# Loading the first half of the input in two transfers, with the first layer-norm statistics started per pair of sequences

A Trainium2 kernel in raw Bass, reviewed for correctness before it was run.

## The reference

~~~python
import numpy as np
import jax
import jax.numpy as jnp
def _softmax(x, axis=-1):
    return jax.nn.softmax(x, axis=axis)
def _gelu(x):
    return jax.nn.gelu(x, approximate=True)
def _silu(x):
    return jax.nn.silu(x)
def _sigmoid(x):
    return jax.nn.sigmoid(x)
def _layernorm(x, axis=-1, eps=1e-05):
    m = jnp.mean(x, axis=axis, keepdims=True)
    v = jnp.var(x, axis=axis, keepdims=True)
    return (x - m) / jnp.sqrt(v + eps)
def _scatter_add(tgt, idx, src, axis=0):
    return tgt.at[idx].add(src)
def _segment_sum(src, seg, n):
    return jax.ops.segment_sum(src, seg, n)
kernel_name = 'mk_adaln_ffn_d1_seqx_r8_489a11'
def setup_inputs(seed: int=0):
    np.random.seed(seed)
    _w = jnp.asarray
    def _rec_inputs():
        import jax
        import jax.numpy as jnp
        _rk = jax.random.key(seed)
        x = 7.22e-05 + 1 * jax.random.normal(jax.random.fold_in(_rk, 1), (8, 128, 256), jnp.float32)
        _lenS = 128 - jax.random.randint(jax.random.fold_in(_rk, 7), (8,), 0, max(1, 128 // 4) + 1, jnp.int32)
        _lenS2 = 128 - jax.random.randint(jax.random.fold_in(_rk, 8), (8,), 0, max(1, 128 // 4) + 1, jnp.int32)
        cond_2048 = 0.0061147 + 1.02565 * jax.random.normal(jax.random.fold_in(_rk, 11), (8, 256), jnp.float32)
        return (x, cond_2048)
    x, cond_2048 = _rec_inputs()
    def _L0_cond_setup():
        import jax, jax.numpy as jnp
        import numpy as np
        DIM = 256
        H = 16
        DH = 128
        INNER = H * DH
        MLP = 4 * DIM
        B, T = (2, 256)
        EPS = 1e-06
        def _ln(x):
            mu = jnp.mean(x, axis=-1, keepdims=True)
            var = jnp.var(x, axis=-1, keepdims=True)
            return (x - mu) * jax.lax.rsqrt(var + EPS)
        key = jax.random.key(seed)
        ks = jax.random.split(key, 12)
        s = 0.02
        return {'x': jax.random.normal(ks[0], (B, T, DIM), jnp.float32), 'timestep_embed': jax.random.normal(ks[1], (B, DIM), jnp.float32), 'ada_w': jax.random.normal(ks[2], (DIM, 6 * DIM), jnp.float32) * s, 'ada_b': jnp.zeros((6 * DIM,), jnp.float32), 'qkv_w': jax.random.normal(ks[3], (DIM, 3 * INNER), jnp.float32) * s, 'qkv_b': jnp.zeros((3 * INNER,), jnp.float32), 'out_w': jax.random.normal(ks[4], (INNER, DIM), jnp.float32) * s, 'out_b': jnp.zeros((DIM,), jnp.float32), 'ffn_w1': jax.random.normal(ks[5], (DIM, MLP), jnp.float32) * s, 'ffn_b1': jnp.zeros((MLP,), jnp.float32), 'ffn_w2': jax.random.normal(ks[6], (MLP, DIM), jnp.float32) * s, 'ffn_b2': jnp.zeros((DIM,), jnp.float32)}
    _L0_cond_all = _L0_cond_setup()
    _L0_cond_in = {k: v for k, v in _L0_cond_all.items() if k in ('ada_w', 'ada_b', 'qkv_w', 'qkv_b', 'out_w', 'out_b', 'ffn_w1', 'ffn_b1', 'ffn_w2', 'ffn_b2')}
    del _L0_cond_all
    def _L0_ffn_setup():
        import jax, jax.numpy as jnp
        import numpy as np
        DIM = 256
        HIDDEN = 1024
        GROUP = 64
        def _ternary_weight(w, group_size):
            wb = w.astype(jnp.bfloat16)
            wg = wb.reshape(-1, group_size)
            scale = jnp.clip(jnp.mean(jnp.abs(wg), axis=-1, keepdims=True), 1e-08, None)
            q = jnp.clip(jnp.round(wg / scale), -1.0, 1.0)
            qs = (q * scale).reshape(w.shape).astype(w.dtype)
            return w + jax.lax.stop_gradient(qs - w)
        def _rms_norm(x):
            eps = jnp.asarray(jnp.finfo(x.dtype).eps, x.dtype)
            ms = jnp.mean(jnp.square(x), axis=-1, keepdims=True)
            return x * jax.lax.rsqrt(ms + eps)
        key = jax.random.key(seed)
        k_x, k_fc, k_proj = jax.random.split(key, 3)
        x = jax.random.normal(k_x, (4, 512, DIM), dtype=jnp.float32)
        W_fc = jax.random.normal(k_fc, (HIDDEN, DIM), dtype=jnp.float32) / np.sqrt(DIM)
        W_proj = jax.random.normal(k_proj, (DIM, HIDDEN), dtype=jnp.float32) / np.sqrt(HIDDEN)
        return {'x': x, 'W_fc': W_fc, 'W_proj': W_proj}
    _L0_ffn_all = _L0_ffn_setup()
    _L0_ffn_in = {k: v for k, v in _L0_ffn_all.items() if k in ('W_fc', 'W_proj')}
    del _L0_ffn_all
    return {'x': x, 'cond_2048': cond_2048, 'L0_cond_ada_w': _L0_cond_in['ada_w'], 'L0_cond_ada_b': _L0_cond_in['ada_b'], 'L0_cond_qkv_w': _L0_cond_in['qkv_w'], 'L0_cond_qkv_b': _L0_cond_in['qkv_b'], 'L0_cond_out_w': _L0_cond_in['out_w'], 'L0_cond_out_b': _L0_cond_in['out_b'], 'L0_cond_ffn_w1': _L0_cond_in['ffn_w1'], 'L0_cond_ffn_b1': _L0_cond_in['ffn_b1'], 'L0_cond_ffn_w2': _L0_cond_in['ffn_w2'], 'L0_cond_ffn_b2': _L0_cond_in['ffn_b2'], 'L0_ffn_W_fc': _L0_ffn_in['W_fc'], 'L0_ffn_W_proj': _L0_ffn_in['W_proj']}
def reference(x, cond_2048, L0_cond_ada_w, L0_cond_ada_b, L0_cond_qkv_w, L0_cond_qkv_b, L0_cond_out_w, L0_cond_out_b, L0_cond_ffn_w1, L0_cond_ffn_b1, L0_cond_ffn_w2, L0_cond_ffn_b2, L0_ffn_W_fc, L0_ffn_W_proj):
    import jax
    import jax.numpy as jnp
    def _L0_cond_ref(x, timestep_embed, ada_w, ada_b, qkv_w, qkv_b, out_w, out_b, ffn_w1, ffn_b1, ffn_w2, ffn_b2):
        import jax, jax.numpy as jnp
        import numpy as np
        DIM = 256
        H = 16
        DH = 128
        INNER = H * DH
        MLP = 4 * DIM
        B, T = (2, 256)
        EPS = 1e-06
        def _ln(x):
            mu = jnp.mean(x, axis=-1, keepdims=True)
            var = jnp.var(x, axis=-1, keepdims=True)
            return (x - mu) * jax.lax.rsqrt(var + EPS)
        Bc, Tc, D = x.shape
        ada = (timestep_embed @ ada_w + ada_b)[:, None, :]
        shift1, scale1, gate1, shift2, scale2, gate2 = jnp.split(ada, 6, axis=-1)
        x1 = _ln(x) * (1.0 + scale1) + shift1
        qkv = (x1 @ qkv_w + qkv_b).reshape(Bc, Tc, 3, H, DH)
        q, k, v = (qkv[:, :, 0], qkv[:, :, 1], qkv[:, :, 2])
        scale = DH ** (-0.5)
        attn = jnp.einsum('bthd,bshd->bhts', q, k) * scale
        attn = jax.nn.softmax(attn, axis=-1)
        attn_out = jnp.einsum('bhts,bshd->bthd', attn, v).reshape(Bc, Tc, INNER)
        attn_out = attn_out @ out_w + out_b
        x = x + gate1 * attn_out
        x2 = _ln(x) * (1.0 + scale2) + shift2
        h = jax.nn.gelu(x2 @ ffn_w1 + ffn_b1, approximate=False)
        x = x + gate2 * (h @ ffn_w2 + ffn_b2)
        return x
    def _L0_ffn_ref(x, W_fc, W_proj):
        import jax, jax.numpy as jnp
        import numpy as np
        DIM = 256
        HIDDEN = 1024
        GROUP = 64
        def _ternary_weight(w, group_size):
            wb = w.astype(jnp.bfloat16)
            wg = wb.reshape(-1, group_size)
            scale = jnp.clip(jnp.mean(jnp.abs(wg), axis=-1, keepdims=True), 1e-08, None)
            q = jnp.clip(jnp.round(wg / scale), -1.0, 1.0)
            qs = (q * scale).reshape(w.shape).astype(w.dtype)
            return w + jax.lax.stop_gradient(qs - w)
        def _rms_norm(x):
            eps = jnp.asarray(jnp.finfo(x.dtype).eps, x.dtype)
            ms = jnp.mean(jnp.square(x), axis=-1, keepdims=True)
            return x * jax.lax.rsqrt(ms + eps)
        w1 = _ternary_weight(W_fc, GROUP)
        h = jnp.einsum('bsd,hd->bsh', x, w1)
        h = jnp.square(jax.nn.relu(h))
        hn = _rms_norm(h)
        w2 = _ternary_weight(W_proj, GROUP)
        return jnp.einsum('bsh,dh->bsd', hn, w2)
    x = x + _L0_ffn_ref(_L0_cond_ref(x, cond_2048, L0_cond_ada_w, L0_cond_ada_b, L0_cond_qkv_w, L0_cond_qkv_b, L0_cond_out_w, L0_cond_out_b, L0_cond_ffn_w1, L0_cond_ffn_b1, L0_cond_ffn_w2, L0_cond_ffn_b2), L0_ffn_W_fc, L0_ffn_W_proj)
    return x
_drawn_inputs = setup_inputs
def setup_inputs(seed=0):
    import zlib
    import numpy as np
    out = dict(_drawn_inputs(seed))
    spreads = {'L0_cond_ada_b': (0.0, 0.8),
     'L0_cond_qkv_b': (0.0, 0.8),
     'L0_cond_out_b': (0.0, 0.8),
     'L0_cond_ffn_b1': (0.0, 0.8),
     'L0_cond_ffn_b2': (0.0, 0.8)}
    factors = {'cond_2048': 5.949,
     'L0_cond_ada_w': 5.724,
     'L0_cond_qkv_w': 8.0,
     'L0_cond_out_w': 8.0,
     'L0_cond_ffn_w1': 8.0,
     'L0_cond_ffn_w2': 8.0}
    for name, (base, spread) in spreads.items():
        noise = np.random.default_rng([zlib.crc32(name.encode()), seed]).standard_normal(out[name].shape)
        drawn = base * np.exp(spread * noise) if base else spread * noise
        out[name] = jnp.asarray(drawn.astype(out[name].dtype))
    for name, factor in factors.items():
        out[name] = (out[name] * factor).astype(out[name].dtype)
    return out
~~~

## The kernel before

This version passed the check below.

Parts that the change does not touch are left out, as marked.

~~~python
from contextlib import ExitStack
import concourse.bass as bass
from concourse import mybir
F32 = mybir.dt.float32
F32R = mybir.dt.float32r
BF16 = mybir.dt.bfloat16
ALU = mybir.AluOpType
ACT = mybir.ActivationFunctionType
AX = mybir.AxisListType
P = 128
B = 8
D = 256
KD = D // P
H = 16
HG = 4
NG = H // HG
SQ = 4
NQ = B // SQ
TQ = SQ * P
HID = 1024
NC = HID // P
UG = NQ * HG
NU = NG * UG
GROUP = 64
SCALE = float(P) ** -0.5
LN_EPS = 1e-6
RMS_EPS = 2.0 ** -23
CLIP = 172 * 2.0 ** -34
HALF_UP = 257.0 / 512.0
SHIFT1, SCALE1, GATE1, SHIFT2, SCALE2, GATE2 = (KD * n for n in range(6))
NA = 6 * KD
QB, KB, VB = NA, NA + H, NA + 2 * H
OB = NA + 3 * H
F1B = OB + KD
F2B = F1B + NC
NBIAS = F2B + KD
BQ, BK, BV, BS, BO, BY = 0, 1, 2, 3, 4, 6
def adaln_block(nc, x, cond, ada_w, ada_b, qkv_w, qkv_b, out_w, out_b, ffn_w1, ffn_b1, ffn_w2, ffn_b2,
                w_fc, w_proj, out):
    ctx = ExitStack()
    with ctx:
        def sb(name, shape, dt=F32):
            return ctx.enter_context(nc.sbuf_tensor(name, shape, dt))
        def sem(name):
            return ctx.enter_context(nc.semaphore(name))
        xt = sb("xt", [P, B, D])
        xr = sb("xr", [P, B, D])
        yT = sb("yT", [P, KD, B * P])
# ... lines 49 to 80 left out
        PIECE = 2 * D
        NS = 2 * PIECE // GROUP
# ... lines 83 to 123 left out
        bank = [ctx.enter_context(nc.psum_tensor(f"bank{n}", [P, TQ], F32)) for n in range(BO)]
        pv_pair = ctx.enter_context(nc.psum_tensor("pv_pair", [P, 2 * TQ], F32))
        bank += [pv_pair[:, 0:TQ], pv_pair[:, TQ:2 * TQ]]
        bank += [ctx.enter_context(nc.psum_tensor(f"bank{n}", [P, TQ], F32)) for n in range(BY, 8)]
        pv_main, pv_rest = (pv_pair[:, :].rearrange("p (s x t) -> p s x t", s=SQ, x=2)[:, :, n, :] for n in range(2))
        cond_in, arow_in, bias_in, ada1_in, ada2_in = (
            sem(n) for n in ("cond_in", "arow_in", "bias_in", "ada1_in", "ada2_in"))
        x_in = [sem(f"x{n}_in") for n in range(NQ)]
        wqk_in, wv_in, wo_in, tern_in = sem("wqk_in"), sem("wv_in"), sem("wo_in"), sem("tern_in")
        w1_in, w2_in, out_done_dma = sem("w1_in"), sem("w2_in"), sem("out_stored")
        zeroed, ident_set, half_set = sem("zeroed"), sem("ident_set"), sem("half_set")
        small_t, small_cp = sem("small_t"), sem("small_cp")
        ada_mm, ada_ready, ada_sum = sem("ada_mm"), sem("ada_ready"), sem("ada_sum")
        st_done, mv_done, ve_done, rstd_done, xn_done, xt_done = (
            sem(n) for n in ("st_done", "mv_done", "ve_done", "rstd_done", "xn_done", "xt_done"))
        mod_a, mod_d, xs_hi, xs_lo = sem("mod_a"), sem("mod_d"), sem("xs_hi"), sem("xs_lo")
        wqk_h, wqk_l, wv_h, wv_l, wo_h, wo_l = (
            sem(n) for n in ("wqk_h", "wqk_l", "wv_h", "wv_l", "wo_h", "wo_l"))
        w1_h, w1_l, w2_h, w2_l = (sem(n) for n in ("w1_h", "w1_l", "w2_h", "w2_l"))
        q_mm, k_mm, s_mm, t_mm, v_mm, pv_mm, out_mm = (
            sem(n) for n in ("q_mm", "k_mm", "s_mm", "t_mm", "v_mm", "pv_mm", "out_mm"))
        q_h, k_h, exp_done, p_h, o_h, v_h = (sem(n) for n in ("q_h", "k_h", "exp_done", "p_h", "o_h", "v_h"))
        o_main = sem("o_main")
        max_done, nb_done, rinv_done, q_l, k_l, p_l, o_l, v_l, y_acc = (
            sem(n) for n in ("max_done", "nb_done", "rinv_done", "q_l", "k_l", "p_l", "o_l", "v_l", "y_acc"))
        norm_done = sem("norm_done")
        t_cast, t_summed, t_scaled, t_thrd, t_cmp, t_q, t_done = (
            sem(n) for n in ("t_cast", "t_summed", "t_scaled", "t_thrd", "t_cmp", "t_q", "t_done"))
        gated, gt_mm, xr_done, xrt_mm, xrT_done = (
            sem(n) for n in ("gated", "gt_mm", "xr_done", "xrt_mm", "xrT_done"))
        f1_mm, gelu_done, h_h, h_l, f2_mm, f2_gated, x3_done = (
            sem(n) for n in ("f1_mm", "gelu_done", "h_h", "h_l", "f2_mm", "f2_gated", "x3_done"))
        wt_mm, w1T_done, w2T_done = sem("wt_mm"), sem("w1T_done"), sem("w2T_done")
        relu_done, scaled, last_done = sem("relu_done"), sem("scaled"), sem("last_done")
        z_mm, r_done, r_h, r_l, sq_done, sq_sum, sum_h, sum_l, sum_mm, y3_mm, fin = (
            sem(n) for n in ("z_mm", "r_done", "r_h", "r_l", "sq_done", "sq_sum", "sum_h", "sum_l", "sum_mm", "y3_mm", "fin"))
        ones_set, ms_done, rms_done = sem("ones_set"), sem("ms_done"), sem("rms_done")
        block = ctx.enter_context(nc.Block())
        qkv_v = qkv_w.rearrange("(k p) (s g n) -> g s p k n", p=P, s=3, g=NG)
        out_v = out_w.rearrange("(g a p) d -> g p a d", g=NG, a=HG)
        w2_v = ffn_w2.rearrange("(n c p) d -> n p c d", n=2, p=P)
        fc_v = w_fc.rearrange("(g n p) d -> g p n d", g=NG, p=P)
        proj_v = w_proj.rearrange("(m p) (g c) -> g p m c", p=P, g=NG)
        V_AT = {1: (4, 5), 2: (6, 7), 5: (0, 1), 6: (2, 3)}
        W1_AT = {4: (0, 1), 5: (2,), 6: (3,)}
        W2_AT = {2: 0, 3: 1, 6: 2, 7: 3}
        Y3 = (2, 3, 4, 5, 7, 2, 3, 6)
        V_FIRST = (BV, BO, BO + 1, BY)
        def v_count(G, j, n):
            return UG * G + SQ + 2 * {1: 0, 2: 1, 5: 2, 6: 3}[j] + n + 1
        def group_units(G, js, last=False):
            for j in js:
                g, jj = (G, j) if j < UG else (G + 1, j - UG)
                vs = V_AT.get(jj, ())
                if last and jj in (5, 6):
                    vs = ()
                yield g, jj, vs, not (last and jj == UG - 1)
        def cols(quad, s=None):
            return slice(quad * TQ, (quad + 1) * TQ) if s is None else slice((quad * SQ + s) * P, (quad * SQ + s + 1) * P)
        def head_output(i):
            return (q_hi, q_lo) if isinstance(i, int) and i == NU - 2 else (o_hi, o_lo)
        def hidden(quad, c):
            if quad == 1:
                return v_hi[:, c, :], v_lo[:, c, :]
            if c < 4:
                return tuple(t[:, c, :] for t in w1_chunks)
            return tuple(t[:, c % 2, :] for t in (wv_chunks if c < 6 else wo_chunks))
        @block.sync
        def _(sp):
            sp.dma_start(xt[:, 0:SQ, :], x[0:SQ].rearrange("b t d -> t b d")).then_inc(x_in[0], 16)
            sp.dma_start(crow, cond).then_inc(cond_in, 16)
            sp.dma_start(arow, ada_b.rearrange("(n p) -> n p", p=P)).then_inc(arow_in, 16)
            sp.dma_start(ada_w1, ada_w[:, 0:2 * D].rearrange("(k p) n -> p k n", p=P)).then_inc(ada1_in, 16)
            sp.dma_start(xt[:, SQ:B, :], x[SQ:B].rearrange("b t d -> t b d")).then_inc(x_in[1], 16)
            for s in range(2):
                sp.dma_start(raw_qk[:, s * KD:(s + 1) * KD, :], qkv_v[0, s]).then_inc(wqk_in, 16)
            sp.dma_start(raw_v[:, :, :], qkv_v[0, 2]).then_inc(wv_in, 16)
            for src, at, n in ((qkv_b, QB, 3 * H), (out_b, OB, KD), (ffn_b1, F1B, NC), (ffn_b2, F2B, KD)):
                sp.dma_start(brow[at - NA:at - NA + n, :], src.rearrange("(n p) -> n p", p=P)).then_inc(bias_in, 16)
            sp.dma_start(ada_w2, ada_w[:, 2 * D:6 * D].rearrange("(k p) n -> p k n", p=P)).then_inc(ada2_in, 16)
            sp.dma_start(raw_o[:, :, :], out_v[0]).then_inc(wo_in, 16)
            sp.dma_start(raw_w2[:, :].rearrange("p (c d) -> p c d", c=NC // 2), w2_v[0]).then_inc(w2_in, 16)
            sp.dma_start(t_raw[:, 0, :].rearrange("p (n d) -> p n d", n=2), fc_v[0]).then_inc(tern_in, 16)
            sp.dma_start(t_raw[:, 1, :].rearrange("p (m c) -> p m c", m=2), proj_v[0]).then_inc(tern_in, 16)
            with sp.Fori(0, NG - 1) as G:
                sp.wait_ge(wv_l, KD * G + KD)
                sp.nop(nofuse=True)
                sp.dma_start(raw_v[:, :, :], qkv_v[bass.ds(G + 1, 1), 2].rearrange("a p k n -> p (a k) n")).then_inc(wv_in, 16)
                sp.wait_ge(wqk_l, HG * G + HG)
                sp.nop(nofuse=True)
                for s in range(2):
                    sp.dma_start(raw_qk[:, s * KD:(s + 1) * KD, :],
                                 qkv_v[bass.ds(G + 1, 1), s].rearrange("a p k n -> p (a k) n")).then_inc(wqk_in, 16)
                sp.wait_ge(wo_l, 2 * G + 2)
                sp.nop(nofuse=True)
                sp.dma_start(raw_o[:, :, :], out_v[bass.ds(G + 1, 1)].rearrange("g p a d -> p (g a) d")).then_inc(wo_in, 16)
                sp.wait_ge(t_cast, G + 1)
                sp.nop(nofuse=True)
                sp.dma_start(t_raw[:, 0, :].rearrange("p (n d) -> p n d", n=2),
                             fc_v[bass.ds(G + 1, 1)].rearrange("g p n d -> p (g n) d")).then_inc(tern_in, 16)
                sp.dma_start(t_raw[:, 1, :].rearrange("p (m c) -> p m c", m=2),
                             proj_v[bass.ds(G + 1, 1)].rearrange("g p m c -> p (g m) c")).then_inc(tern_in, 16)
            sp.wait_ge(wqk_l, HG * NG)
            sp.dma_start(raw_w1.rearrange("p (k n) -> p k n", k=KD), ffn_w1.rearrange("(k p) n -> p k n", p=P)).then_inc(w1_in, 16)
            sp.wait_ge(w2_l, 2)
            sp.dma_start(raw_w2[:, :].rearrange("p (c d) -> p c d", c=NC // 2), w2_v[1]).then_inc(w2_in, 16)
            for b in range(B):
                if b < B - 1:
                    sp.wait_ge(fin, b + 1)
                else:
                    sp.wait_ge(last_done, 1)
                sp.dma_start(out[b], xr[:, b, :]).then_inc(out_done_dma, 16)
            sp.wait_ge(out_done_dma, 16 * B)
        @block.gpsimd
        def _(pool):
            nc.gpsimd.memset(ident[:, :], 0.0).then_inc(zeroed, 1)
            nc.gpsimd.memset(neg_half[:, :], -0.5).then_inc(half_set, 1)
            pool.wait_ge(zeroed, 1)
            nc.gpsimd.affine_select(out=ident[:, :], in_=ident[:, :], compare_op=ALU.not_equal, fill=1.0,
                                    base=0, pattern=[[-1, P]], channel_multiplier=1).then_inc(ident_set, 1)
            def lo_part(lo, raw, hi, hi_sem, count, lo_sem):
                pool.wait_ge(hi_sem, count)
                nc.gpsimd.tensor_tensor(lo, raw, hi.bitcast(F32), ALU.subtract).then_inc(lo_sem, 1)
            def wv_lo_part(k, count):
                lo_part(wv_lo[:, k, :], raw_v[:, k, :], wv_hi[:, k, :], wv_h, count, wv_l)
            def wqk_lo_part(a, count):
                s = slice(a * P, (a + 1) * P)
                lo_part(wqk_lo[:, :, s], raw_qk[:, :, s], wqk_hi[:, :, s], wqk_h, count, wqk_l)
            def wo_lo_part(n, count):
                s = slice(2 * n, 2 * n + 2)
                lo_part(wo_lo[:, s, :], raw_o[:, s, :], wo_hi[:, s, :], wo_h, count, wo_l)
            def w1_lo_part(n):
                s = slice(n * TQ, (n + 1) * TQ)
                lo_part(w1_lo[:, s], raw_w1[:, s], w1_hi[:, s], w1_h, n + 1, w1_l)
            def w2_lo_part(n):
                s, r = slice(n * TQ, (n + 1) * TQ), slice(n % 2 * TQ, (n % 2 + 1) * TQ)
                lo_part(w2_lo[:, s], raw_w2[:, r], w2_hi[:, s], w2_h, n + 1, w2_l)
# ... lines 261 to 332 left out
            for quad in range(NQ):
                for c in range(1, NC - quad):
# ... lines 335 to 337 left out
                    nc.gpsimd.tensor_tensor(h2_sum[:, quad, :], h2_sum[:, quad, :], h2[:, c % 2, :], ALU.add).then_inc(sq_sum, 1)
                    if quad and c == 1:
                        row_scale(0)
            row_scale(1)
            pool.wait_ge(scaled, 1)
            nc.gpsimd.tensor_tensor(xr[:, B - 1, :], h2[:, 1, 0:D], xt[:, B - 1, :], ALU.add).then_inc(last_done, 1)
        @block.scalar
        def _(act):
# ... lines 346 to 393 left out
            def unit(G, j, vs, more, last=False):
                i = UG * G + j
                if not (isinstance(i, int) and i == 0):
                    p_hi_part(i - 1)
                act.wait_ge(nb_done, i + 1)
# ... lines 399 to 425 left out
                else:
                    if j == 2:
                        act.wait_ge(tern_in, 32 * NG)
                        nc.scalar.activation(t_bf[:, :], t_raw[:, :, :].rearrange("p a b -> p (a b)"), ACT.Copy).then_inc(t_cast, 1)
                    if j in W2_AT and j != UG - 1:
                        w2_hi_part(W2_AT[j])
                    for n in W1_AT.get(j, ()):
# ... lines 433 to 435 left out
                if vs:
                    v_hi_part(vs[0], v_count(G, j, 0))
                if last and j == UG - 1:
                    copy_xrT(0, bank[0:2])
                    act.wait_ge(half_set, 1)
                    nc.scalar.activation(scratch[:, :], neg_half[:, :], ACT.Gelu)
                if not (isinstance(i, int) and i == 0):
                    o_hi_part(*before(G, j))
                if last and j == UG - 1:
                    p_hi_part(i)
                if vs:
# ... lines 447 to 478 left out
                act.wait_ge(f1_mm, n + 1)
                if n >= 2:
                    act.wait_ge(h_l, n - 1)
                nc.scalar.activation(hbuf[:, n % 2, :], bank[n % 2][:, :], ACT.Gelu,
                                     bias=bias[:, F1B + c:F1B + c + 1]).then_inc(gelu_done, 1)
                act.wait_ge(gelu_done, n + 1)
                hi_part(v_hi[:, c, :], hbuf[:, n % 2, :], h_h)
            def x3_hi(quad):
                for k in range(KD):
                    act.wait_ge(x3_done, KD * quad + k + 1)
                    hi_part(x_hi[:, k, cols(quad)], xfull[:, k, :], xs_hi)
            for c in range(NC):
                ffn1_gelu(0, c)
            modulate(3, SHIFT2, SCALE2, bank[BO:BO + 2])
            copy_xrT(1, bank[2:4])
            act.wait_ge(half_set, 1)
            nc.scalar.activation(ones[:, :], neg_half[:, 0:2], ACT.Copy, scale=-2.0).then_inc(ones_set, 1)
            for c in range(NC):
                ffn1_gelu(1, c)
                if c == 4:
                    x3_hi(0)
            def relu_of(quad, c):
                n = NC * quad + c
                act.wait_ge(z_mm, n + 1)
                if n >= 2:
                    act.wait_ge(r_done, n - 1)
                nc.scalar.activation(relu[:, n % 2, :], bank[n % 2][:, :], ACT.Relu).then_inc(relu_done, 1)
            def ternary_hidden(quad, c):
                n = NC * quad + c
                act.wait_ge(r_done, n + 1)
                hi_part(hidden(quad, c)[0], hbuf[:, n % 2, :], r_h)
                if c:
                    if c > 2:
                        act.wait_ge(sq_sum, (NC - 1) * quad + c - 2)
                    elif quad:
                        act.wait_ge(sq_sum, (NC - 1) * quad)
                    dst = h2[:, c % 2, :]
                else:
                    dst = h2_sum[:, quad, :]
                nc.scalar.activation(dst, hbuf[:, n % 2, :], ACT.Square).then_inc(sq_done, 1)
            def sum_hi(quad):
                act.wait_ge(sq_sum, (NC - 1) * (quad + 1))
                hi_part(h2_hi[quad][:, :], h2_sum[:, quad, :], sum_h)
            relu_of(0, 0)
            for c in range(NC):
                if c + 1 < NC:
                    relu_of(0, c + 1)
                ternary_hidden(0, c)
            x3_hi(1)
            sum_hi(0)
            relu_of(1, 0)
            for c in range(NC):
                if c + 1 < NC:
                    relu_of(1, c + 1)
                ternary_hidden(1, c)
            sum_hi(1)
            act.wait_ge(y3_mm, B)
            act.wait_ge(rms_done, 2)
            nc.scalar.activation(h2[:, 1, 0:D], bank[Y3[B - 1]][:, 0:D], ACT.Copy, scale=rms[:, B - 1:B]).then_inc(scaled, 1)
        @block.vector
        def _(dve):
            nc.vector.memset(yT[:, :, :], 0.0).then_inc(y_acc, 1)
            dve.wait_ge(ident_set, 1)
            nc.vector.tensor_copy(ident_bf[:, :], ident[:, :]).then_inc(ident_set, 1)
            def stats_of(e, src):
                quad = e % NQ
                for s in range(SQ):
                    m = nc.vector.bn_stats(stats[:, e * SQ + s, :], src[:, quad * SQ + s, :])
                m.then_inc(st_done, 1)
                dve.wait_ge(st_done, e + 1)
                for s in range(SQ):
                    m = nc.vector.bn_aggr(mv[:, e * SQ + s, :], stats[:, e * SQ + s, :])
                m.then_inc(mv_done, 1)
            def normalise(e, src):
                quad = e % NQ
                dve.wait_ge(mv_done, e + 1)
                dve.wait_ge(rstd_done, e + 1)
                if e:
                    dve.wait_ge(xt_done, e)
                if e == NQ:
                    dve.wait_ge(w1_l, 4)
                xn_e = xn if e < NQ else xn2
                for s in range(SQ):
                    n = e * SQ + s
                    m = nc.vector.tensor_scalar(xn_e[:, s, :], src[:, quad * SQ + s, :], mv[:, n, 0:1], rstd[:, n:n + 1],
                                                ALU.subtract, ALU.mult)
                m.then_inc(xn_done, 1)
            def modulate(e, shift, scale, src):
                quad = e % NQ
                dve.wait_ge(xt_done, e + 1)
                dve.wait_ge(ada_ready, 1 if e < NQ else 2)
                if e:
                    dve.wait_ge(xs_lo, KD * e)
                for s in range(SQ):
                    b = quad * SQ + s
                    m = nc.vector.tensor_scalar(xfull[:, 1, s * P:(s + 1) * P], src[1][:, s * P:(s + 1) * P],
                                                ada[:, scale + 1, b:b + 1], ada[:, shift + 1, b:b + 1], ALU.mult, ALU.add)
                m.then_inc(mod_d, 1)
                dve.wait_ge(mod_d, e + 1)
                split_lo(quad, KD * e)
            def split_lo(quad, count):
                for k in range(KD):
                    dve.wait_ge(xs_hi, count + k + 1)
                    nc.vector.tensor_tensor(x_lo[:, k, cols(quad)], xfull[:, k, :], x_hi[:, k, cols(quad)].bitcast(F32),
                                            ALU.subtract).then_inc(xs_lo, 1)
            def biased_lo(lo, psum, at, hi, ready, count, lo_sem):
                dve.wait_ge(ready, count)
                nc.vector.scalar_tensor_tensor(out=lo[:, :], in0=psum[:, :], scalar=bias[:, bass.ds(at, 1)],
                                               in1=hi[:, :].bitcast(F32), op0=ALU.add, op1=ALU.subtract).then_inc(lo_sem, 1)
            def plain_lo(lo, psum, hi, ready, count, lo_sem):
                dve.wait_ge(ready, count)
                nc.vector.tensor_tensor(lo, psum, hi.bitcast(F32), ALU.subtract).then_inc(lo_sem, 1)
            def v_lo_part(b, count, src=BV):
                plain_lo(v_lo[:, b, :], bank[src][:, :], v_hi[:, b, :], v_h, count, v_l)
            def p_lo_part(i):
                plain_lo(p_split[:, :, 1, :], bank[BV][:, :].rearrange("p (s t) -> p s t", s=SQ), p_split[:, :, 0, :], p_h, i + 1, p_l)
            def o_lo_part(G, j, left=pv_left):
                i = UG * G + j
                dve.wait_ge(o_h, i + 1)
                if not isinstance(i, int) or i:
                    dve.wait_ge(o_l, i)
                left, hi, lo = (t.rearrange("p (s t) -> p s t", s=SQ) for t in (left, *(o[:, :] for o in head_output(i))))
                nc.vector.scalar_tensor_tensor(out=left, in0=pv_main, scalar=bias[:, bass.ds(HG * G + VB + j % HG, 1)],
                                               in1=hi.bitcast(F32), op0=ALU.add, op1=ALU.subtract).then_inc(o_main, 1)
                dve.wait_ge(o_main, i + 1)
                nc.vector.tensor_tensor(lo, pv_rest, left, ALU.add).then_inc(o_l, 1)
            def before(G, j, n):
                return (G, j - n) if j >= n else (G - 1, UG + j - n)
            def accumulate(i, G, quad, last=False):
                dve.wait_ge(out_mm, i + 1)
                dve.wait_ge(y_acc, NQ * G + quad + 1)
                for c in range(KD):
                    y = yT[:, c, cols(quad)]
                    if last:
                        m = nc.vector.scalar_tensor_tensor(out=y, in0=bank[BY + c][:, :], scalar=bias[:, OB + c:OB + c + 1], in1=y,
# ... lines 614 to 616 left out
                m.then_inc(y_acc, 1)
                if last:
                    dve.wait_ge(y_acc, NQ * G + quad + 2)
                    for c in range(KD):
                        y = yT[:, c, cols(quad)].rearrange("p (s t) -> p s t", s=SQ)
                        m = nc.vector.tensor_tensor(y, y, seq_scale(GATE1 + c, quad), ALU.mult)
                    m.then_inc(gated, 1)
            def seq_scale(chunk, quad):
                return ada[:, chunk, quad * SQ:(quad + 1) * SQ].unsqueeze(2).broadcast_to([P, SQ, P])
            def ternary_scale(G):
                dve.wait_ge(t_cast, G + 1)
                w = t_bf[:, :].rearrange("p (s c) -> p s c", c=GROUP)
                nc.vector.tensor_reduce(t_sum[:, :], w, axis=AX.X, op=ALU.add, apply_absolute_value=True).then_inc(t_summed, 1)
                dve.wait_ge(t_summed, G + 1)
                nc.vector.tensor_scalar(t_scale[:, :], t_sum[:, :], 1.0 / GROUP, CLIP, ALU.mult, ALU.max).then_inc(t_scaled, 1)
                dve.wait_ge(t_scaled, G + 1)
                nc.vector.tensor_scalar(t_thr[:, :], t_scale[:, :], HALF_UP, None, ALU.mult).then_inc(t_thrd, 1)
            def ternary_compare(G, sign):
                dve.wait_ge(t_thrd, G + 1)
                w = t_bf[:, :].rearrange("p (s c) -> p s c", c=GROUP)
                dst = (t_up if sign > 0 else t_dn)[:, :].rearrange("p (s c) -> p s c", c=GROUP)
                nc.vector.scalar_tensor_tensor(out=dst, in0=w, scalar=float(sign), in1=t_thr[:, :].unsqueeze(2).broadcast_to([P, NS, GROUP]),
                                               op0=ALU.mult, op1=ALU.is_gt).then_inc(t_cmp, 1)
            def add_residual(quad):
                dve.wait_ge(gt_mm, quad + 1)
                for n in range(2):
                    s = slice(quad * SQ + 2 * n, quad * SQ + 2 * n + 2)
                    m = nc.vector.tensor_tensor(xr[:, s, :].rearrange("p s d -> p (s d)"), bank[BO + n][:, :],
                                                xt[:, s, :].rearrange("p s d -> p (s d)"), ALU.add)
                m.then_inc(xr_done, 1)
            def unit(G, j, vs, more, last=False):
                i = UG * G + j
                first = isinstance(i, int) and i == 0
                dve.wait_ge(s_mm, i + 1)
                nc.vector.tensor_reduce(negmax[:, j % 2, :], bank[BS][:, :].rearrange("p (s t) -> p s t", s=SQ),
                                        axis=AX.X, op=ALU.max, negate=True).then_inc(max_done, 1)
                dve.wait_ge(max_done, i + 1)
                nc.vector.tensor_scalar(nbias[:, j % 2, :], negmax[:, j % 2, :], SCALE, None, ALU.mult).then_inc(nb_done, 1)
                if not isinstance(i, int) or i >= 2:
                    o_lo_part(*before(G, j, 2))
                if not first:
                    p_lo_part(i - 1)
                dve.wait_ge(exp_done, i + 1)
                nc.vector.reciprocal(rinv[:, j % 2, :], rowsum[:, j % 2, :]).then_inc(rinv_done, 1)
                if more:
                    G1, j1 = (G, j + 1) if j < UG - 1 else (G + 1, 0)
                    biased_lo(q_lo, bank[BQ], HG * G1 + QB + j1 % HG, q_hi, q_h, i + 2, q_l)
                    if last and j == UG - 2:
                        add_residual(0)
                    biased_lo(k_lo, bank[BK], HG * G1 + KB + j1 % HG, k_hi, k_h, i + 2, k_l)
                if vs:
                    v_lo_part(vs[0], v_count(G, j, 0))
                if j == 5:
                    accumulate(i - 2, G, 0, last)
                if j == 1 and not (isinstance(G, int) and G == 0):
                    accumulate(i - 2, G - 1, 1)
                if last and j == UG - 2:
                    dve.wait_ge(xr_done, 1)
                    stats_of(2, xr)
                if last and j == UG - 1:
                    normalise(2, xr)
                if j == 3:
                    ternary_scale(G)
                if j in (4, 7) and not (last and j == UG - 1):
                    ternary_compare(G, 1 if j == 4 else -1)
                if vs:
                    v_lo_part(vs[1], v_count(G, j, 1), BQ)
            dve.wait_ge(x_in[0], 16)
            stats_of(0, xt)
            normalise(0, xt)
            dve.wait_ge(x_in[1], 16)
            stats_of(1, xt)
            def ada_part(n, c0, c1, s0, src):
                dve.wait_ge(small_cp, 2)
                dve.wait_ge(ada_mm, 1 + SQ * n)
                nc.vector.tensor_tensor(ada[:, c0:c1, :], src[:, c0 * B:c1 * B].rearrange("p (c b) -> p c b", b=B),
                                        bias[:, c0:c1].unsqueeze(2).broadcast_to([P, c1 - c0, B]), ALU.add).then_inc(ada_sum, 1)
                dve.wait_ge(ada_sum, n + 1)
                nc.vector.tensor_scalar(ada[:, s0:s0 + KD, :], ada[:, s0:s0 + KD, :], 1.0, None, ALU.add).then_inc(ada_ready, 1)
            ada_part(0, 0, GATE1, SCALE1, bank[5])
            modulate(0, SHIFT1, SCALE1, bank[0:2])
            normalise(1, xt)
            dve.wait_ge(small_cp, 3)
            biased_lo(q_lo, bank[BQ], QB, q_hi, q_h, 1, q_l)
            biased_lo(k_lo, bank[BK], KB, k_hi, k_h, 1, k_l)
            modulate(1, SHIFT1, SCALE1, bank[6:8])
            v_lo_part(0, 1)
            unit(0, 0, (), True)
            v_lo_part(1, 2, V_FIRST[1])
            for b in range(2, SQ):
                v_lo_part(b, b + 1, V_FIRST[b])
            ada_part(1, GATE1, NA, SCALE2, bank[7])
            unit(0, 1, V_AT[1], True)
            with dve.Fori(0, NG - 1) as G:
                for g, j, vs, more in group_units(G, range(2, UG + 2)):
                    unit(g, j, vs, more)
            for g, j, vs, more in group_units(NG - 1, range(2, UG), last=True):
                unit(g, j, vs, more, last=True)
            o_lo_part(NG - 1, UG - 2)
            p_lo_part(NU - 1)
            modulate(2, SHIFT2, SCALE2, bank[0:2])
            o_lo_part(NG - 1, UG - 1, h2[:, 0, :])
            ternary_compare(NG - 1, -1)
            def h_lo_part(quad, c):
                n = NC * quad + c
                plain_lo(v_lo[:, c, :], hbuf[:, n % 2, :], v_hi[:, c, :], h_h, n + 1, h_l)
            def x3_steps(quad):
                def gate(c):
                    def step():
                        if c == 0:
                            dve.wait_ge(f2_mm, quad + 1)
                            dve.wait_ge(xs_lo, KD * (4 + quad))
                        nc.vector.scalar_tensor_tensor(
                            out=xfull[:, c, :].rearrange("p (s t) -> p s t", s=SQ), in0=bank[BY + c][:, :].rearrange("p (s t) -> p s t", s=SQ),
                            scalar=bias[:, F2B + c:F2B + c + 1], in1=seq_scale(GATE2 + c, quad),
                            op0=ALU.add, op1=ALU.mult).then_inc(f2_gated, 1)
                    return step
                def residual(c):
                    def step():
                        dve.wait_ge(f2_gated, KD * quad + c + 1)
                        dve.wait_ge(xrT_done, quad + 1)
                        nc.vector.tensor_tensor(xfull[:, c, :], xfull[:, c, :], yT[:, c, cols(quad)], ALU.add).then_inc(x3_done, 1)
                    return step
                return gate(0), gate(1), residual(0), residual(1)
            for c in range(NC):
                h_lo_part(0, c)
                if c == 0:
                    accumulate(NU - 1, NG - 1, 1, last=True)
                if c == 3:
                    add_residual(1)
                if c == 4:
                    dve.wait_ge(xr_done, 2)
                    stats_of(3, xr)
                if c == 6:
                    normalise(3, xr)
# ... lines 752 to 791 left out
            def finish(b):
                dve.wait_ge(y3_mm, b + 1)
                dve.wait_ge(rms_done, b // SQ + 1)
                nc.vector.scalar_tensor_tensor(out=xr[:, b, :], in0=bank[Y3[b]][:, 0:D], scalar=rms[:, b:b + 1],
                                               in1=xt[:, b, :], op0=ALU.mult, op1=ALU.add).then_inc(fin, 1)
            for n in range(2):
                copy_wT(2 + n)
# ... lines 799 to 830 left out
        def _(pe):
            def split_mm(dst, terms, start=True, stop=True):
                for n, (ah, al, bh, bl) in enumerate(terms):
                    nc.tensor.matmul(dst, ah, bh, start=start and n == 0, stop=False)
                    nc.tensor.matmul(dst, ah, bl, start=False, stop=False)
                    m = nc.tensor.matmul(dst, al, bh, start=False, stop=stop and n == len(terms) - 1)
                return m
            def project(dst, qk, a, quad):
# ... lines 839 to 864 left out
            def pv(G, j):
                a, quad = j % HG, j // HG
                pe.wait_ge(p_l, UG * G + j + 1)
                if isinstance(G, int) and UG * G + j == NU - 2:
                    pe.wait_ge(o_l, NU - 2)
                pe.wait_ge(v_l, UG * G + SQ * (quad + 1))
# ... lines 871 to 890 left out
            def unit(G, j, vs, more, extra=None):
                i = UG * G + j
                known = isinstance(i, int)
                blocks = UG * G + SQ + {2: 2, 3: 4, 6: 6, 7: 8}[j] if j in ((2, 3) if known and G == NG - 1 else (2, 3, 6, 7)) else None
                scores(i, known and i == 0)
                if not known or i >= 1:
                    transpose_p(i - 1, (j - 1) % 2, None if blocks is None else blocks - 1)
# ... lines 898 to 901 left out
                if extra:
                    extra()
                if known and i == NU - 1:
                    transpose_xr(0, bank[0:2])
                    out_product(*before(G, j, 2))
# ... lines 907 to 912 left out
                VG = G + 1 if j in (5, 6) else G
# ... lines 914 to 1004 left out
            def ffn2_chunk(quad, n, c):
# ... lines 1006 to 1008 left out
                m = split_mm(bank[BY + c][:, :], [(w2_hi[:, w], w2_lo[:, w], v_hi[:, n, :], v_lo[:, n, :])],
                             start=n == 0, stop=n == NC - 1)
                if n == NC - 1 and c == KD - 1:
                    m.then_inc(f2_mm, 1)
            def ffn2(quad, c):
# ... lines 1014 to 1056 left out
            def ternary1(quad, c):
# ... lines 1058 to 1060 left out
                for k in range(KD):
                    w = w1T[:, k * HID + c * P:k * HID + (c + 1) * P]
                    for part in (x_hi, x_lo):
                        m = nc.tensor.matmul(bank[n % 2][:, :], w, part[:, k, cols(quad)],
                                             start=k == 0 and part is x_hi, stop=k == KD - 1 and part is x_lo)
                m.then_inc(z_mm, 1)
            def ternary2(quad, c, seqs):
                pe.wait_ge(r_l, NC * quad + c + 1)
                for s in seqs:
                    if quad and c == 0 and s in (1, 2):
                        pe.wait_ge(fin, s)
                    for n, part in enumerate(hidden(quad, c)):
                        m = nc.tensor.matmul(bank[Y3[quad * SQ + s]][:, 0:D], part[:, s * P:(s + 1) * P], w2T[:, c * D:(c + 1) * D],
                                             start=c == 0 and n == 0, stop=c == NC - 1 and n == 1)
                    if c == NC - 1:
                        m.then_inc(y3_mm, 1)
# ... lines 1077 to 1101 left out
            LAG = 3
# ... lines 1103 to 1122 left out
_INS = ['x', 'cond_2048', 'L0_cond_ada_w', 'L0_cond_ada_b', 'L0_cond_qkv_w', 'L0_cond_qkv_b', 'L0_cond_out_w',
        'L0_cond_out_b', 'L0_cond_ffn_w1', 'L0_cond_ffn_b1', 'L0_cond_ffn_w2', 'L0_cond_ffn_b2',
        'L0_ffn_W_fc', 'L0_ffn_W_proj']
_OUTS = [((8, 128, 256), 'float32')]
def kernel(**inputs):
# ... lines 1128 to 1133 left out
    for name in _INS:
        a = _np.ascontiguousarray(inputs[name])
        arrays[f"in_{name}_dram"] = a
        args.append(nc.dram_tensor(f"in_{name}_dram", a.shape, _mybir.dt.from_np(a.dtype), kind="ExternalInput").ap())
    for i, (shape, dtype) in enumerate(_OUTS):
        dt = _mybir.dt.from_np(_np.dtype(dtype))
        args.append(nc.dram_tensor(f"out_{i}_dram", shape, dt, kind="ExternalOutput").ap())
# ... lines 1141 to 1144 left out
~~~

## The change

The first four sequences of `x` arrive in two DMAs of two sequences each instead of one DMA of four. VectorE waits inside `stats_of` for the pair it is about to read, so `bn_stats` on sequences 0 and 1 can start while sequences 2 and 3 are still arriving. The aim is to shorten the start of the kernel, where the first layer norm waits on the input. Later calls of `stats_of` keep their existing waits.

~~~diff
--- before.py
+++ after.py
@@ -189,9 +189,10 @@
                 return tuple(t[:, c, :] for t in w1_chunks)
             return tuple(t[:, c % 2, :] for t in (wv_chunks if c < 6 else wo_chunks))
         @block.sync
         def _(sp):
-            sp.dma_start(xt[:, 0:SQ, :], x[0:SQ].rearrange("b t d -> t b d")).then_inc(x_in[0], 16)
+            for b in range(0, SQ, 2):
+                sp.dma_start(xt[:, b:b + 2, :], x[b:b + 2].rearrange("b t d -> t b d")).then_inc(x_in[0], 16)
             sp.dma_start(crow, cond).then_inc(cond_in, 16)
             sp.dma_start(arow, ada_b.rearrange("(n p) -> n p", p=P)).then_inc(arow_in, 16)
             sp.dma_start(ada_w1, ada_w[:, 0:2 * D].rearrange("(k p) n -> p k n", p=P)).then_inc(ada1_in, 16)
             sp.dma_start(xt[:, SQ:B, :], x[SQ:B].rearrange("b t d -> t b d")).then_inc(x_in[1], 16)
@@ -542,8 +543,10 @@
             nc.vector.tensor_copy(ident_bf[:, :], ident[:, :]).then_inc(ident_set, 1)
             def stats_of(e, src):
                 quad = e % NQ
                 for s in range(SQ):
+                    if e == 0 and s % 2 == 0:
+                        dve.wait_ge(x_in[0], 16 * (s // 2 + 1))
                     m = nc.vector.bn_stats(stats[:, e * SQ + s, :], src[:, quad * SQ + s, :])
                 m.then_inc(st_done, 1)
                 dve.wait_ge(st_done, e + 1)
                 for s in range(SQ):
@@ -680,9 +683,8 @@
                 if j in (4, 7) and not (last and j == UG - 1):
                     ternary_compare(G, 1 if j == 4 else -1)
                 if vs:
                     v_lo_part(vs[1], v_count(G, j, 1), BQ)
-            dve.wait_ge(x_in[0], 16)
             stats_of(0, xt)
             normalise(0, xt)
             dve.wait_ge(x_in[1], 16)
             stats_of(1, xt)
~~~

## The check

The check is the build for the chip, then a run in the instruction-level simulator with its race detector on. The run must end, and the outputs must be finite and agree with the reference within bounds. The ways it can end:

A. it passes
B. a data race: two accesses to the same memory (SBUF, PSUM or DRAM) that nothing orders, a PSUM bank conflict among them
C. a semaphore race: a wait that different increments can meet, or an increment or clear that is not ordered with a wait and can change what the wait sees
D. deadlock or hang: instructions wait on each other for ever, whether the build finds the cycle, the simulator stops, or the run times out
E. NaN or inf turns up in an output or on the way
F. wrong values: finite, but they differ from the reference by more than the check allows
G. a read of memory that was never written or still holds another tile's data, or an access out of bounds
H. the build refuses the kernel: no space, an operand or instruction that the hardware rules do not allow, or a check of the builder such as low-precision accumulation
I. the chip stops the program with an error

## The review, before the run

**Semaphore `x_in[0]`, the changed protocol.** Sync now issues two DMAs back to back: `for b in range(0, SQ, 2)` with `.then_inc(x_in[0], 16)` on each. No wait stands between them, so both are in flight together and the final value is 32. VectorE waits `dve.wait_ge(x_in[0], 16 * (s // 2 + 1))`, which is 16 before s=0 and 32 before s=2.

The wait for 32 is sound, because 32 is the sum of everything ever added.

The wait for 16 names no particular transfer. The Trainium skill's DMA page says that a DMA's 16 is made of one increment from each participating engine, that the engines finish independently, and that two DMAs in flight on one semaphore can satisfy a wait meant for the first.

Each transfer has 128 partitions outermost, so it spreads over 16 engines. Suppose engines 0–7 finish their shares of both DMAs before engines 8–15 finish any. The count is then 8 + 8 = 16, yet on that page's swizzle partitions 64–127 of `xt[:, 0:2, :]` have not landed. `bn_stats` on s=0 would read them too early. Issuing both from the sync queue does not close this, since the same page denies FIFO completion per issuing engine.

Even with whole-transfer increments of 16, the second DMA finishing first would meet the wait. No wait in the code excludes that.

**How the rest of the kernel shares semaphores.**
- `x_in` has one semaphore per half, and `ada1_in` and `ada2_in` are separate.
- `tern_in` takes two DMAs per group, but the visible wait is for the full sum, `32 * NG`.
- `out_done_dma` is waited at `16 * B`, also the full sum.
- `wv_in` and `w2_in` get their next DMA only after the consumer's `wv_l` or `w2_l` wait.

In the visible code, the new wait for 16 is the only one for a partial sum with another contributor in flight.

**Data in `xt`.** The two DMAs write disjoint slices, `xt[:, 0:2, :]` and `xt[:, 2:4, :]`, so they do not conflict. `bn_stats` for s=2 and 3 follows the wait for 32. `normalise(0, xt)` runs on the same engine after that wait, so its reads of all four sequences are covered. Only the reads for s=0 and 1 rest on the doubtful wait.

**Other calls of `stats_of`.** The guard `e == 0` is a Python value. `stats_of(1, xt)` still follows `dve.wait_ge(x_in[1], 16)`. Calls 2 and 3 read `xr` after `xr_done`. `st_done` and `mv_done` still get one increment per call, so `e + 1` remains right.

**Deadlock.** Two increments of 16 reach 32, and nothing VectorE does is needed for the DMAs to complete. The removed top-level wait has been replaced inside the function. No hang is found.

**Shapes and build.** `x[b:b + 2].rearrange("b t d -> t b d")` is [128, 2, 256], matching `xt[:, b:b + 2, :]`. The last dim is contiguous, with 1 KiB runs. No new tile or semaphore is allocated.

**Numerics.** The arithmetic is untouched. If the simulator completes the two DMAs in order, the values equal the old ones, so a failure would come from the race detector rather than from the comparison.

**Least trust:** the wait for 16 on `x_in[0]` in `stats_of`. The remaining doubt is whether the detector treats two DMAs of one queue as ordered. If it does, the kernel passes. If it judges the read rather than the wait, it would report a data race on `xt`.

Chances: A 13%, B 6%, C 77%, D 1%, E 0.5%, F 1%, G 0.5%, H 0.5%, I 0.5%.

Forecast: C

## The result

The version failed with a semaphore race.

~~~text
SemaphoreRace: DVE (I-1151) waits for semaphore $105 x0_in >= 16, which can be met by SP (I-52) (incremented it to 16) and also by SP (I-53) (incremented it to 32): on hardware the wait may pass after either.
~~~

## The repair

A later version passed the same check. Against the failing version:

~~~diff
--- before.py
+++ after.py
@@ -122,19 +122,19 @@
         w2T = wqk_lo[:, :, :].rearrange("p a b -> p (a b)")
         pv_left = hbuf[:, 0, :]
         bank = [ctx.enter_context(nc.psum_tensor(f"bank{n}", [P, TQ], F32)) for n in range(BO)]
         pv_pair = ctx.enter_context(nc.psum_tensor("pv_pair", [P, 2 * TQ], F32))
         bank += [pv_pair[:, 0:TQ], pv_pair[:, TQ:2 * TQ]]
         bank += [ctx.enter_context(nc.psum_tensor(f"bank{n}", [P, TQ], F32)) for n in range(BY, 8)]
         pv_main, pv_rest = (pv_pair[:, :].rearrange("p (s x t) -> p s x t", s=SQ, x=2)[:, :, n, :] for n in range(2))
         cond_in, arow_in, bias_in, ada1_in, ada2_in = (
             sem(n) for n in ("cond_in", "arow_in", "bias_in", "ada1_in", "ada2_in"))
-        x_in = [sem(f"x{n}_in") for n in range(NQ)]
+        x_first, x_in = [sem(f"x_first{n}_in") for n in range(2)], [sem(f"x{n}_in") for n in range(NQ)]
         wqk_in, wv_in, wo_in, tern_in = sem("wqk_in"), sem("wv_in"), sem("wo_in"), sem("tern_in")
         w1_in, w2_in, out_done_dma = sem("w1_in"), sem("w2_in"), sem("out_stored")
         zeroed, ident_set, half_set = sem("zeroed"), sem("ident_set"), sem("half_set")
         small_t, small_cp = sem("small_t"), sem("small_cp")
         ada_mm, ada_ready, ada_sum = sem("ada_mm"), sem("ada_ready"), sem("ada_sum")
         st_done, mv_done, ve_done, rstd_done, xn_done, xt_done = (
             sem(n) for n in ("st_done", "mv_done", "ve_done", "rstd_done", "xn_done", "xt_done"))
         mod_a, mod_d, xs_hi, xs_lo = sem("mod_a"), sem("mod_d"), sem("xs_hi"), sem("xs_lo")
         wqk_h, wqk_l, wv_h, wv_l, wo_h, wo_l = (
@@ -185,19 +185,19 @@
         def hidden(quad, c):
             if quad == 1:
                 return v_hi[:, c, :], v_lo[:, c, :]
             if c < 4:
                 return tuple(t[:, c, :] for t in w1_chunks)
             return tuple(t[:, c % 2, :] for t in (wv_chunks if c < 6 else wo_chunks))
         @block.sync
         def _(sp):
             for b in range(0, SQ, 2):
-                sp.dma_start(xt[:, b:b + 2, :], x[b:b + 2].rearrange("b t d -> t b d")).then_inc(x_in[0], 16)
+                sp.dma_start(xt[:, b:b + 2, :], x[b:b + 2].rearrange("b t d -> t b d")).then_inc(x_first[b // 2], 16)
             sp.dma_start(crow, cond).then_inc(cond_in, 16)
             sp.dma_start(arow, ada_b.rearrange("(n p) -> n p", p=P)).then_inc(arow_in, 16)
             sp.dma_start(ada_w1, ada_w[:, 0:2 * D].rearrange("(k p) n -> p k n", p=P)).then_inc(ada1_in, 16)
             sp.dma_start(xt[:, SQ:B, :], x[SQ:B].rearrange("b t d -> t b d")).then_inc(x_in[1], 16)
             for s in range(2):
                 sp.dma_start(raw_qk[:, s * KD:(s + 1) * KD, :], qkv_v[0, s]).then_inc(wqk_in, 16)
             sp.dma_start(raw_v[:, :, :], qkv_v[0, 2]).then_inc(wv_in, 16)
             for src, at, n in ((qkv_b, QB, 3 * H), (out_b, OB, KD), (ffn_b1, F1B, NC), (ffn_b2, F2B, KD)):
                 sp.dma_start(brow[at - NA:at - NA + n, :], src.rearrange("(n p) -> n p", p=P)).then_inc(bias_in, 16)
@@ -539,19 +539,19 @@
         @block.vector
         def _(dve):
             nc.vector.memset(yT[:, :, :], 0.0).then_inc(y_acc, 1)
             dve.wait_ge(ident_set, 1)
             nc.vector.tensor_copy(ident_bf[:, :], ident[:, :]).then_inc(ident_set, 1)
             def stats_of(e, src):
                 quad = e % NQ
                 for s in range(SQ):
                     if e == 0 and s % 2 == 0:
-                        dve.wait_ge(x_in[0], 16 * (s // 2 + 1))
+                        dve.wait_ge(x_first[s // 2], 16)
                     m = nc.vector.bn_stats(stats[:, e * SQ + s, :], src[:, quad * SQ + s, :])
                 m.then_inc(st_done, 1)
                 dve.wait_ge(st_done, e + 1)
                 for s in range(SQ):
                     m = nc.vector.bn_aggr(mv[:, e * SQ + s, :], stats[:, e * SQ + s, :])
                 m.then_inc(mv_done, 1)
             def normalise(e, src):
                 quad = e % NQ
                 dve.wait_ge(mv_done, e + 1)
~~~

## Which parts matter

Each of these was run through the same check:

- only the part of the repair at lines 131 to 131 (from `x_in = [sem(f"x{n}_in") for n in range(NQ)]`) of the failing version: failed with a semaphore race, as before
- the repair without its part at lines 194 to 194 (from `sp.dma_start(xt[:, b:b + 2, :], x[b:b + 2].rearrange("b t d -> t b d")`) of the failing version: deadlocked ("DeadlockException: Deadlock detected! / simulate(): machine quiescent with 49 timeline(s) still parked — deadlock: /   core 0 I-1151: parked on SemWait { wait: SyncWait { sync_type: semaphore, id: 105, ant_name: Some("x_first0_in"), wait_mode: sem_ge_imm, wait_value: Some(16), wait_reg: None }, receive_overhead_ns: 7 }")
- the repair without its part at lines 548 to 548 (from `dve.wait_ge(x_in[0], 16 * (s // 2 + 1))`) of the failing version: deadlocked ("DeadlockException: Deadlock detected! / simulate(): machine quiescent with 49 timeline(s) still parked — deadlock: /   core 0 I-1151: parked on SemWait { wait: SyncWait { sync_type: semaphore, id: 107, ant_name: Some("x0_in"), wait_mode: sem_ge_imm, wait_value: Some(16), wait_reg: None }, receive_overhead_ns: 7 }")

## Why

**The fault.** Three facts in the code meet on one semaphore.

- Sync issues two DMAs in `for b in range(0, SQ, 2):`, with SQ = 4, so b is 0 and 2. Both end in `.then_inc(x_in[0], 16)`.
- Nothing stands between the two issues, so both can be in flight at once.
- VectorE waits in `stats_of` with `dve.wait_ge(x_in[0], 16 * (s // 2 + 1))`. With `e == 0` this runs at s = 0 for 16 and at s = 2 for 32.

`x_in[0]` was made with the name `x0_in`, which is the semaphore in the message. Of the two waits only the one at s = 0 asks for 16, so I-1151 is that wait. The message names I-52 and I-53 on SP as able to meet it. They are the two increments of the loop, the only ones of `x_in[0]` in the printed code.

The wait is meant to say that sequences 0 and 1 have landed. A count of 16 says only that 16 increments came from somewhere. If engines 0–7 finish their shares of both DMAs before engines 8–15 finish any, the count is 16 while part of `xt[:, 0:2, :]` may still be arriving, and `bn_stats` at s = 0 reads it.

In the simulated run I-52 took the count to 16 and I-53 took it to 32. The detector objects because no instruction enforces that order. The earlier version had one DMA and one wait for 16, so the value had one meaning.

The wait for 32 at s = 2 is not named in the message. It equals the sum of both increments, so it can pass only when both transfers have finished.

**The repair.** It gives each DMA its own semaphore:

- `x_first` declares two semaphores.
- The loop increments `x_first[b // 2]`: index 0 for b = 0 and index 1 for b = 2.
- The wait becomes `dve.wait_ge(x_first[s // 2], 16)`: index 0 at s = 0 and index 1 at s = 2.

Each wait for 16 is now the full sum of a semaphore with one contributor, and that contributor writes exactly the two sequences read next. This cures the ordering and does not merely quiet the detector. The split transfer and the early start of `bn_stats` remain.

**Which parts matter.** The runs show that the DMA line and the wait line are each needed and that the declaration alone is not enough. No run left out the declaration, but the other two lines name `x_first` and cannot stand without it.

- The declaration alone leaves the code on `x_in[0]`, and the semaphore race returns.
- Without the DMA line, Sync still increments `x_in[0]`, while VectorE in `stats_of` waits on `x_first0_in`. Nothing printed increments it, and the run deadlocks with I-1151 parked there.
- Without the wait line, Sync increments `x_first`, while VectorE waits on `x0_in` for 16. The increments have moved away, and the run deadlocks.

Neither deadlock is a cycle. Each is a wait whose increment goes to another semaphore. The repair contains no unrelated lines, though `x_in[0]` is left without an increment.

**Not settled.** No run shows a wrong value or a stale read from this version. A single wait for 32 before the loop would also have one meaning, at the cost of the early start; it was not run. Whether the race detector would have reported anything else after this first message is not shown.

## On a chip

It can do harm on a chip: `bn_stats` could read part of sequences 0 and 1 before they land, giving wrong statistics with no error. This rests on the Trainium skill's page on DMA bandwidth and descriptors, which describes two DMAs in flight on one semaphore passing a wait early and stale data being read in one test program on trn2. Nothing shown measures this kernel on a chip.

## The review in hindsight

The review was right and chose the letter that came. The deciding step was to ask what each wait value can mean: "The wait for 16 names no particular transfer." It set that against the wait for 32, which is the whole sum, and so isolated one line.

It gave two routes to an early pass. The tool's message counts whole increments, to 16 and to 32, so it matches the review's second route: "Even with whole-transfer increments of 16, the second DMA finishing first would meet the wait." The mixture of eight engines from each DMA is a chip argument that the message does not show.

Its stated doubt, whether the detector treats two DMAs of one queue as ordered, is settled by the message: it does not, for these two. No real flaw is found in the review's verdict on the wait for 16.

## What to carry to other kernels

When one DMA is split into several so that a consumer can start early, check every wait on the shared semaphore. With several transfers in flight on one semaphore, a wait that some of their increments can meet without the rest names no particular transfer, even when one queue issues them all. The repair that passed here gave each separately awaited piece its own semaphore; a wait for the full sum is the other form to consider. With either, check that no other DMA in flight together with the awaited ones can add to that semaphore before the wait is met. Change the increment and its wait together, because moving only one of them left VectorE parked for ever in the runs above.
